# A change to a kernel

A Trainium2 kernel in Tile. Each change is traced through the code before it is run; then its result is given, and at the end why.

## The inputs

From the reference program:

~~~python
kernel_name = 'mk_conv_preact_d4_conv_nchw512_4be8a2'
~~~

The reference program's inputs, by name, type and shape:

~~~text
x: float32 [1, 512, 64, 64]
L0_conv_wq: float32 [512, 512]
L0_conv_wk: float32 [512, 512]
L0_conv_wv: float32 [512, 512]
L0_conv_wo: float32 [512, 512]
L1_conv_w_in: float32 [1024, 512]
L1_conv_b_in: float32 [1024]
L1_conv_dw_w: float32 [896, 1, 7, 7]
L1_conv_dw_b: float32 [896]
L1_conv_pw0_w: float32 [256, 128]
L1_conv_pw0_b: float32 [256]
L1_conv_pw1_w: float32 [512, 256]
L1_conv_pw1_b: float32 [512]
L1_conv_w_out: float32 [512, 512]
L1_conv_b_out: float32 [512]
L2_conv_w_in: float32 [1024, 512]
L2_conv_b_in: float32 [1024]
L2_conv_dw_w: float32 [896, 1, 7, 7]
L2_conv_dw_b: float32 [896]
L2_conv_pw0_w: float32 [256, 128]
L2_conv_pw0_b: float32 [256]
L2_conv_pw1_w: float32 [512, 256]
L2_conv_pw1_b: float32 [512]
L2_conv_w_out: float32 [512, 512]
L2_conv_b_out: float32 [512]
L3_conv_w_qkv: float32 [768, 512, 1, 1]
L3_conv_s_qkv: float32 [768]
L3_conv_b_qkv: float32 [768]
L3_conv_w_dw: float32 [768, 1, 5, 5]
L3_conv_s_dw: float32 [768]
L3_conv_b_dw: float32 [768]
L3_conv_w_pw: float32 [768]
L3_conv_s_pw: float32 [768]
L3_conv_b_pw: float32 [768]
L3_conv_g_norm: float32 [512]
L3_conv_bt_norm: float32 [512]
L3_conv_w_proj: float32 [512, 512, 1, 1]
L3_conv_s_proj: float32 [512]
L3_conv_b_proj: float32 [512]
~~~

## The kernel

This version passes the check below. Parts that the changes do not touch are left out, as marked.

~~~python
import math
from contextlib import ExitStack
import concourse.bass as bass
import concourse.tile as tile
from concourse import mybir
from concourse.bass import ts
from concourse.masks import make_identity
from concourse._compat import with_exitstack
FP = mybir.dt.float32
AF = mybir.ActivationFunctionType
ALU = mybir.AluOpType
AX = mybir.AxisListType
PSUM = bass.MemoryType.PSUM
P = 128
C = 512
NC = C // P
H = W = 64
N = H * W
BLK = 512
NB = N // BLK
ROWS = BLK // W
HEADS = 8
D = C // HEADS
GROUP = 16
GN_EPS = 1e-5
KS = 7
NDW = 7
KS3 = 5
NQKV = 6
L3_EPS = 1e-5
_VECS = []
for _l in ("L1", "L2"):
    _VECS += [
        (f"{_l}_conv_b_in", 8),
        (f"{_l}_conv_dw_b", 7),
        (f"{_l}_conv_pw0_b", 2),
        (f"{_l}_conv_pw1_b", 4),
        (f"{_l}_conv_b_out", 4),
    ]
for _v in ("s_qkv", "b_qkv"):
    _VECS.append((f"L3_conv_{_v}", 6))
for _v in ("g_norm", "bt_norm", "s_proj", "b_proj"):
    _VECS.append((f"L3_conv_{_v}", 4))
_VEC_AT, _at = {}, 0
for _v, _n in _VECS:
    _VEC_AT[_v] = (_at, _n)
    _at += _n
NVEC = _at
class _Form:
    def __init__(self, phy, phx, jy, by, bx, oy, ox):
        self.phy, self.phx, self.jy, self.by, self.bx, self.oy, self.ox = (
            phy, phx, jy, by, bx, oy, ox,
        )
        self.planes = phy * phx
        self.ch = 32 // self.planes
        self.rows, self.w = H // phy, W // phx
        self.half = self.rows // 2
# ... lines 58 to 60 left out
        self.rounds = BLK // self.n
        self.nr = 16 // self.ch
FORM = _Form(2, 4, 2, 2, 3, (-1, -2), (-1, -1, -1, -1))
FORM3 = _Form(4, 4, 2, 1, 2, (0, 0, -1, -1), (0, 0, -1, -1))
def _group_params(nc, small, psum, stats, gmask):
    mv = small.tile([P, NC, 2], FP, tag="gn_mv", name="gn_mv")
    for c in range(NC):
        nc.vector.bn_aggr(mv[:, c, :], stats[:, c, :, :].rearrange("p b s -> p (b s)"))
    ps = psum.tile([P, BLK], FP, tag="mm", name="gn_ps")
    nc.tensor.matmul(ps[:, 0:NC], gmask, mv[:, :, 0], start=True, stop=True)
    mean = small.tile([P, NC], FP, tag="gn_mean", name="gn_mean")
    nc.vector.tensor_copy(mean, ps[:, 0:NC])
    d = small.tile([P, NC], FP, tag="gn_d", name="gn_d")
    nc.vector.tensor_sub(d, mv[:, :, 0], mean)
    nc.vector.tensor_mul(d, d, d)
    nc.vector.tensor_add(d, d, mv[:, :, 1])
    ps = psum.tile([P, BLK], FP, tag="mm", name="gn_ps")
    nc.tensor.matmul(ps[:, 0:NC], gmask, d, start=True, stop=True)
    a = small.tile([P, NC], FP, tag="gn_a", name="gn_a")
    nc.vector.tensor_scalar(a, ps[:, 0:NC], GN_EPS, None, ALU.add)
    s = small.tile([P, NC], FP, tag="gn_s", name="gn_s")
    nc.scalar.activation(s, a, AF.Sqrt)
    r = small.tile([P, NC], FP, tag="gn_r", name="gn_r")
    nc.vector.reciprocal(r, s)
    t = small.tile([P, NC], FP, tag="gn_t", name="gn_t")
    nc.vector.tensor_mul(t, r, r)
    nc.vector.tensor_mul(t, t, a)
    nc.vector.tensor_scalar(t, t, -0.5, 1.5, ALU.mult, ALU.add)
    nc.vector.tensor_mul(r, r, t)
    return mean, r
@with_exitstack
def trunk_kernel(ctx: ExitStack, tc: tile.TileContext, a: dict, out: bass.AP):
    nc = tc.nc
    base = ctx.enter_context(tc.tile_pool(name="base", bufs=1))
    small = ctx.enter_context(tc.tile_pool(name="small", bufs=1))
    X = base.tile([P, NC, N], FP, tag="X", name="X")
# ... lines 97 to 100 left out
    vec = base.tile([P, NVEC], FP, tag="vec", name="vec")
    nc.gpsimd.dma_start(out=vec, in_=a["vecs"])
    def vcol(name, i):
        at, n = _VEC_AT[name]
        return vec[:, at + i : at + i + 1]
    def vall(name):
        at, n = _VEC_AT[name]
        return vec[:, at : at + n]
    ident = base.tile([P, P], FP, tag="ident", name="ident")
    make_identity(nc, ident)
    gmask = base.tile([P, P], FP, tag="gmask", name="gmask")
    nc.gpsimd.memset(gmask, 1.0 / GROUP)
    for cm, step, first in ((1, -GROUP, 0), (-1, GROUP, GROUP - 1)):
# ... lines 114 to 122 left out
    neg2 = base.tile([D, 1], FP, tag="neg2", name="neg2")
    nc.vector.memset(neg2, -2.0)
    def new_stats():
        return small.tile([P, NC, NB, 6], FP, tag="stats", name="stats")
    dram = ctx.enter_context(tc.tile_pool(name="dram", bufs=1, space=bass.MemoryType.DRAM))
    F = [dram.tile([P, FORM.planes, FORM.plane], FP, tag=f"F{i}", name=f"F{i}") for i in range(NDW)]
    F3 = [
        dram.tile([P, FORM3.planes, FORM3.plane], FP, tag=f"G{i}", name=f"G{i}")
# ... lines 131 to 135 left out
def _attention_general(tc, a, X, O, ident, neg2):
    nc = tc.nc
    scale = D ** -0.5
    gain_in = 1.0 / math.sqrt(C)
    KR = 97
    NT = N // P
    QT = BLK // P
    with tc.tile_pool(name="att1", bufs=1) as p1, tc.tile_pool(
        name="att2", bufs=2
    ) as p2, tc.tile_pool(name="pt", bufs=4) as ptp, tc.tile_pool(
        name="ps_s", bufs=4, space=PSUM
    ) as ps_s, tc.tile_pool(name="ps_av", bufs=2, space=PSUM) as ps_av, tc.tile_pool(
        name="ps_mm", bufs=2, space=PSUM
    ) as ps_mm:
        qa = p1.tile([KR, N], FP, tag="qa", name="qa")
        ka = p1.tile([KR, N], FP, tag="ka", name="ka")
# ... lines 152 to 155 left out
        V = p1.tile([P, NT, 3 * D], FP, tag="V", name="V")
        nc.gpsimd.memset(V[:, :, D : 2 * D], 1.0)
        def project(h):
            w = p1.tile([P, NC, P], FP, tag="wqk", name=f"wqk{h}")
            nc.sync.dma_start(out=w, in_=a["L0_wqk"][h])
            for b in range(NB):
                cols = ts(b, BLK)
                ps = ps_mm.tile([P, BLK], FP, tag="mm", name="ps_qk")
                for c in range(NC):
                    nc.tensor.matmul(
                        ps, w[:, c, :], X[:, c, cols], start=(c == 0), stop=(c == NC - 1)
                    )
                nc.scalar.activation(qa[0:D, cols], ps[0:D, :], AF.Copy, scale=2 * scale * gain_in)
                nc.vector.tensor_scalar(ka[0:D, cols], ps[D:P, :], gain_in, None, ALU.mult)
                sq = p2.tile([D, BLK], FP, tag="sq", name="sq")
                nc.scalar.activation(sq, qa[0:D, cols], AF.Square)
                psa = ps_mm.tile([P, BLK], FP, tag="mm", name="ps_a")
                nc.tensor.matmul(psa[0:1, :], neg2, sq, start=True, stop=True)
                nc.vector.tensor_copy(qa[96:97, cols], psa[0:1, :])
                nc.scalar.copy(ka[64:65, cols], psa[0:1, :])
        def values(pair):
            w = p1.tile([P, NC, P], FP, tag="wv", name=f"wv{pair}")
            nc.sync.dma_start(out=w, in_=a["L0_wv"][pair])
            for g in range(NT // QT):
                ps = ps_mm.tile([P, BLK], FP, tag="mm", name="ps_v")
# ... lines 181 to 195 left out
        def largest(b):
            psm = ps_mm.tile([P, BLK], FP, tag="mm", name="ps_m")
            for i in range(QT):
                t = b * QT + i
                mx = p2.tile([P, NB], FP, tag="mx", name="mx")
                for j in range(NB):
                    ps = ps_s.tile([P, BLK], FP, tag="s", name="ps_s1")
# ... lines 203 to 206 left out
                m = p2.tile([P, 1], FP, tag="m", name="m")
# ... lines 208 to 211 left out
        def attend(h, b):
            pair, odd = divmod(h, 2)
            cols = ts(b, BLK)
            av = ps_av.tile([P, BLK], FP, tag="av", name="av")
            pts = {}
            def score(t):
                ps = ps_s.tile([P, BLK], FP, tag="s", name="ps_s2")
                nc.tensor.matmul(ps, ka[:, ts(t, P)], qa[:, cols], start=True, stop=True)
                pts[t] = ptp.tile([P, BLK], FP, tag="pt", name="pt")
                nc.scalar.activation(pts[t], ps, AF.Exp)
# ... lines 222 to 235 left out
            rd = p2.tile([P, BLK], FP, tag="rd", name="rd")
# ... lines 237 to 260 left out
SUM_LOW, SUM_HIGH = 1e-20, 1e30
def _attention_pairs(tc, a, X, QO, gmask, small, new_stats, okay):
    nc = tc.nc
    scale = D ** -0.5
    gain_in = 1.0 / math.sqrt(C)
    NT = N // P
    QT = BLK // P
    AHEAD = 2
    with tc.tile_pool(name="att1", bufs=1) as p1, tc.tile_pool(
        name="att2", bufs=2
    ) as p2, tc.tile_pool(name="att3", bufs=3) as p3, tc.tile_pool(name="pt", bufs=5) as ptp, tc.tile_pool(
        name="ps_s", bufs=3, space=PSUM
    ) as ps_s, tc.tile_pool(name="ps_av", bufs=1, space=PSUM) as ps_av:
        class _Halves:
            def tile(self, shape, dtype, tag, name):
                return ps_s.tile([P, 2 * BLK], FP, tag="s", name=name)[:, 0:BLK]
        ps_mm = _Halves()
        _normalize(tc, X, gmask, small, ps_mm, new_stats)
        halves = p1.tile([P, 2], FP, tag="halves", name="halves")
# ... lines 280 to 282 left out
        ones = p1.tile([P, D], FP, tag="ones", name="ones")
        nc.vector.memset(ones, 1.0)
        good = p1.tile([P, BLK], FP, tag="good", name="good")
        nc.vector.memset(good, 1.0)
        K = p1.tile([P, N], FP, tag="K", name="K")
        V = p1.tile([P, NT, P], FP, tag="V", name="V")
        A = p1.tile([P, NT, 2], FP, tag="A", name="A")
        def project(pair):
            w = p1.tile([P, 3, NC, P], FP, tag="wqkv", name=f"wqkv{pair}")
            nc.sync.dma_start(out=w, in_=a["L0_wqkv"][pair])
            Q = QO[pair]
            psa = ps_mm.tile([P, BLK], FP, tag="mm", name="ps_a")
            for b in range(NB):
                cols = ts(b, BLK)
                for n in range(2):
                    ps = ps_s.tile([P, 2 * BLK], FP, tag="s", name="ps_qk")[:, 0:BLK]
                    for c in range(NC):
                        nc.tensor.matmul(
                            ps, w[:, n, c, :], X[:, c, cols], start=(c == 0), stop=(c == NC - 1)
                        )
                    if n == 0:
                        nc.scalar.activation(Q[:, cols], ps, AF.Copy, scale=2 * scale * gain_in)
                    else:
                        nc.vector.tensor_scalar(K[:, cols], ps, gain_in, None, ALU.mult)
                sq = p3.tile([P, BLK], FP, tag="row", name="sq")
                nc.scalar.activation(sq, Q[:, cols], AF.Square)
                ps = ps_s.tile([P, 2 * BLK], FP, tag="s", name="ps_v")[:, 0:BLK]
                for i in range(QT):
                    for c in range(NC):
                        nc.tensor.matmul(
                            ps[:, ts(i, P)],
                            X[:, c, ts(b * QT + i, P)],
                            w[:, 2, c, :],
                            start=(c == 0),
                            stop=(c == NC - 1),
                        )
                nc.vector.tensor_scalar(
                    V[:, ts(b, QT), :].rearrange("p t d -> p (t d)"), ps, gain_in, None, ALU.mult
                )
                for i in range(QT):
                    t = b * QT + i
                    nc.tensor.matmul(
                        psa[:, 2 * t : 2 * t + 2], sq[:, ts(i, P)], halves, start=True, stop=True
                    )
            nc.vector.tensor_copy(A.rearrange("p t h -> p (t h)"), psa[:, 0 : 2 * NT])
        def scores(pair, b, t):
            cols = ts(b, BLK)
            ps = ps_s.tile([P, 2 * BLK], FP, tag="s", name="ps_s")
            pt = ptp.tile([P, 2 * BLK], FP, tag="pt", name="pt")
# ... lines 332 to 346 left out
        def values(av, t, pt):
            for half in range(2):
                keys = slice(half * D, (half + 1) * D)
                for h in range(2):
                    rows = slice(h * D, (h + 1) * D)
                    nc.tensor.matmul(
                        av[half][rows, :], V[keys, t, rows], pt[keys, ts(h, BLK)],
                        start=(t == 0), stop=(t == NT - 1),
                    )
        def close(pair, b, av, acc):
            ps = ps_mm.tile([P, BLK], FP, tag="mm", name="ps_d")
# ... lines 358 to 361 left out
            rd = p3.tile([P, BLK], FP, tag="row", name="rd")
# ... lines 363 to 368 left out
        for pair in range(HEADS // 2):
            project(pair)
            done = None
            for b in range(NB):
                av = [
                    ps_av.tile([P, BLK], FP, tag=f"av{i}", name=f"av{i}") for i in range(2)
                ]
                acc = p2.tile([P, 2 * BLK], FP, tag="acc", name="acc")
# ... lines 377 to 392 left out
                avs = p3.tile([P, BLK], FP, tag="row", name="avs")
# ... lines 394 to 397 left out
        one = p1.tile([P, 1], FP, tag="one", name="one")
        nc.vector.tensor_reduce(one, good, AX.X, ALU.min)
        ps = ps_mm.tile([P, BLK], FP, tag="mm", name="ps_ok")
        nc.tensor.matmul(ps[0:1, 0:1], one, ones[:, 0:1], start=True, stop=True)
        nc.vector.tensor_scalar(okay, ps[0:1, 0:1], float(P), None, ALU.is_ge)
def _attention(tc, a, X, vcol, ident, gmask, neg2, small, new_stats):
    nc = tc.nc
    gain_out = 1.0 / math.sqrt(C)
    opool = tc.alloc_tile_pool(name="opool", bufs=1, side="right")
    O = [opool.tile([P, N], FP, tag=f"O{i}", name=f"O{i}") for i in range(NC)]
    okay = small.tile([1, 1], mybir.dt.int32, tag="okay", name="okay")
# ... lines 409 to 413 left out
    with tc.tile_pool(name="wo", bufs=1, side="right") as wop, tc.tile_pool(
        name="xin", bufs=2, side="right"
    ) as xinp, tc.tile_pool(name="ps_o", bufs=4, space=PSUM) as ps_o:
        wo = wop.tile([P, NC, C], FP, tag="wo", name="wo")
        nc.scalar.dma_start(out=wo, in_=a["L0_wo"])
        for b in range(NB):
            cols = ts(b, BLK)
            xin = xinp.tile([P, NC, BLK], FP, tag="xin", name="xin")
            for c in range(NC):
                nc.sync.dma_start(out=xin[:, c, :], in_=a["x"][c, :, cols])
            for o in range(NC):
                ps = ps_o.tile([P, BLK], FP, tag="o", name="ps_o")
# ... lines 426 to 435 left out
class _PlaneConv:
    def __init__(self, ctx, tc, form, F, tmp, psum, nl, bufs):
        nc = self.nc = tc.nc
        self.tc, self.f, self.F, self.tmp, self.psum, self.nl = tc, form, F, tmp, psum, nl
        f = form
        sp = ctx.enter_context(tc.tile_pool(name="pcv", bufs=1))
        self.sp3 = ctx.enter_context(tc.tile_pool(name="pcs", bufs=bufs))
        self.pair = 2 if f.n < 256 else 1
        self.out = {}
        for oy in sorted(set(f.oy)):
            for ox in sorted(set(f.ox)):
                for i in range(4 // len(set(f.oy)) // len(set(f.ox))):
                    t = sp.tile(
# ... lines 449 to 452 left out
        self.turned = sp.tile([P, f.n // 32, f.planes, 32], FP, tag="turned", name="turned")
    def matmul(self, *args, **kw):
        self.tc.keep_in_program_order(self.nc.tensor.matmul(*args, **kw))
    def pixels(self, x, k):
        f = self.f
        py, px = divmod(k * self.pair, f.phx)
        v = x.rearrange("p (r y w x) -> p y x r w", r=f.rows, y=f.phy, x=f.phx)
        return v[:, py, px : px + self.pair, :, :]
    def take(self, i, k, fill):
        f = self.f
        py, px = divmod(k * self.pair, f.phx)
# ... lines 464 to 473 left out
    def load(self, i, hf, wT, r):
        nc, f = self.nc, self.f
        nl = self.nl
        w = self.sp3.tile([P, nl, 4, f.by * f.bx, 32], FP, tag="T", name="T")
        nc.sync.dma_start(
            out=w.rearrange("p r g b m -> p r (g b m)"),
            in_=wT[i, r : r + nl].rearrange("r p x -> p r x"),
        )
        run = (f.half + f.by - 1) * f.fw
        S = self.sp3.tile([P, nl, 4, run], FP, tag="S", name="S")
        F = self.F[i]
        chan = f.planes * f.plane
        for j in range(4):
            rho, jy = divmod(j, f.jy)
            src = bass.AP(
                F.tensor,
                F.offset
                + (rho * f.nr + r) * 4 * f.ch * chan
                + (hf * f.half + jy * f.by) * f.fw,
                [[f.plane, 32], [f.ch * chan, 4 * nl], [1, run]],
            )
            nc.sync.dma_start(out=S[ts(j, 32)].rearrange("p r g n -> p (r g) n"), in_=src)
        return w, S
    def conv(self, i, hf, wT, leave, dst):
        nc, f = self.nc, self.f
        for r0 in range(0, f.nr, f.rounds):
            ps = [self.psum.tile([P, BLK], FP, tag="cv", name="ps_cv") for _ in range(2)]
            for r in range(r0, r0 + f.rounds):
                if r % self.nl == 0:
                    w, S = self.load(i, hf, wT, r)
                for b in range(f.by * f.bx):
                    by, bx = divmod(b, f.bx)
                    for rho in range(2):
                        rows = ts(rho, 64)
                        for g in range(4):
                            self.matmul(
                                ps[rho][ts(g, 32), ts(r - r0, f.n)].rearrange(
                                    "p (r w) -> p r w", w=f.w
                                ),
                                w[rows, r % self.nl, g, b, :],
                                S[rows, r % self.nl, g, :].rearrange(
                                    "p (r w) -> p r w", w=f.fw
                                )[:, by : by + f.half, bx : bx + f.w],
                                start=(b == 0),
                                stop=(b == f.by * f.bx - 1),
                            )
            for rho in range(2):
                self.leave(ps[rho], rho * f.nr + r0, leave)
        nb = f.n // 32
        for q in range(4):
            if f.phy == 4:
                out = dst[q].rearrange("p (r w x) -> p x r w", w=f.w, x=f.phx)
                turned = self.turned[:, :, ts(q, f.phx), :]
            else:
                out = dst[q].rearrange("p (r y w x) -> p y x r w", y=f.phy, w=f.w, x=f.phx)
                turned = self.turned[:, ts(q, nb // 4), :, :]
            nc.vector.transpose(out, turned.rearrange("p b l c -> p l b c"))
    def leave(self, ps, v0, leave):
        nc, f = self.nc, self.f
        e = self.tmp.tile([P, BLK], FP, tag="tmp", name="E")
        for r in range(f.rounds):
            leave(e[:, ts(r, f.n)], ps[:, ts(r, f.n)], v0 + r)
        c0 = v0 * f.ch
        nc.vector.transpose(
            self.turned[:, :, :, c0 : c0 + f.rounds * f.ch].rearrange(
                "p b l (r c) -> p r b l c", c=f.ch
            ),
            e.rearrange("p (r b l c) -> p r b l c", r=f.rounds, l=f.planes, c=f.ch),
        )
@with_exitstack
def _gated_convs(ctx, tc, a, X, vcol, gmask, small, new_stats, stats, F):
    nc = tc.nc
    wp = ctx.enter_context(tc.tile_pool(name="cw", bufs=1))
    w2p = ctx.enter_context(tc.tile_pool(name="cw2", bufs=6))
    tmp = ctx.enter_context(tc.tile_pool(name="ctmp", bufs=6))
    hp = ctx.enter_context(tc.tile_pool(name="ch", bufs=24))
    ps_mm = ctx.enter_context(tc.tile_pool(name="ps_mm", bufs=4, space=PSUM))
    ps_cv = ctx.enter_context(tc.tile_pool(name="ps_cv", bufs=4, space=PSUM))
    pc = _PlaneConv(ctx, tc, FORM, F, tmp, ps_cv, 1, 4)
    for layer in ("L1", "L2"):
        pre = f"{layer}_conv_"
        dwb = wp.tile([P, NDW, 2 * FORM.nr], FP, tag="dwb", name=f"dwb_{layer}")
        nc.sync.dma_start(out=dwb, in_=a[f"{layer}_dwb"])
        pw0 = wp.tile([P, 256], FP, tag="pw0", name=f"pw0_{layer}")
        nc.sync.dma_start(out=pw0, in_=a[f"{layer}_pw0"])
        pw1 = wp.tile([P, 2, 512], FP, tag="pw1", name=f"pw1_{layer}")
        nc.sync.dma_start(out=pw1, in_=a[f"{layer}_pw1"])
        def weights(name, i):
            t = w2p.tile([P, NC, P], FP, tag="w", name=f"{name}_{layer}")
            nc.sync.dma_start(out=t, in_=a[f"{layer}_{name}"][i])
            return t
        w_gate = wp.tile([P, NC, P], FP, tag="w_gate", name=f"w_gate_{layer}")
        nc.sync.dma_start(out=w_gate, in_=a[f"{layer}_w_in"][0])
        w_in = [weights("w_in", 1 + i) for i in range(4)]
        mean, rstd = _group_params(nc, small, ps_mm, stats, gmask)
        stats = new_stats()
        def normal(view, shape):
            xn = []
            for c in range(NC):
                t = tmp.tile([P, BLK], FP, tag="tmp", name="xn")
                nc.vector.tensor_scalar(
                    shape(t), view(X[:, c, :]), mean[:, c : c + 1], rstd[:, c : c + 1],
                    ALU.subtract, ALU.mult,
                )
                xn.append(t)
            return xn
        def product(w, hs):
            ps = ps_mm.tile([P, BLK], FP, tag="mm", name="ps")
            for c, h in enumerate(hs):
                pc.matmul(ps, w(c), h, start=(c == 0), stop=(c == len(hs) - 1))
            return ps
        def fused(chunks, k):
            xn = normal(
                lambda x: pc.pixels(x, k)[:, 0],
                lambda t: t.rearrange("p (r w) -> p r w", w=FORM.w),
            )
            for i in chunks:
                ps = product(lambda c: w_in[i][:, c, :], xn)
                pc.take(
                    i, k,
                    lambda dst: nc.scalar.activation(
                        dst[:, 0], ps.rearrange("p (r w) -> p r w", w=FORM.w), AF.Identity,
                        bias=vcol(pre + "b_in", 1 + i),
                    ),
                )
                if k == 7 and len(w_in) < NDW:
                    w_in.append(weights("w_in", 1 + len(w_in)))
        H0, H1, H2 = {}, {}, {}
        def finish(i, hf, d):
            for q in range(4):
                if i == 0:
                    xn = normal(lambda x: x[:, ts(4 * hf + q, BLK)], lambda t: t)
                    ps = product(lambda c: w_gate[:, c, :], xn)
                    bias = vcol(pre + "b_in", 0)
                    H0[q] = d[q]
                elif i < 3:
                    o = i - 1
                    ps = product(lambda c: pw0[:, ts(o, P)], [H0[q]])
                    bias = vcol(pre + "pw0_b", o)
                    H1[o, q] = d[q]
                else:
                    o = i - 3
                    ps = product(lambda c: pw1[:, c, ts(o, P)], [H1[0, q], H1[1, q]])
                    bias = vcol(pre + "pw1_b", o)
                    H2[o, q] = d[q]
                nc.vector.scalar_tensor_tensor(d[q], ps, bias, d[q], ALU.add, ALU.mult)
        def project(b, h2):
            for o in range(NC):
                ps = product(lambda c: w_out[o][:, c, :], h2)
                xs = X[:, o, ts(b, BLK)]
                nc.vector.scalar_tensor_tensor(
                    xs, ps, vcol(pre + "b_out", o), xs, ALU.add, ALU.add
                )
                nc.vector.bn_stats(stats[:, o, b, :], xs)
        made = [(chunks, k) for chunks in ((0, 1), (2, 3), (4, 5), (6,)) for k in range(8)]
        def fill(n):
            for _ in range(n):
                if made:
                    fused(*made.pop(0))
        fill(10)
        then = {0: 3, 1: 5, 2: 5, 3: 9}
        units = [(i, hf) for hf in range(2) for i in range(NDW)]
        last = None
        w_out = []
        waiting = []
        for k, (i, hf) in enumerate(units):
            d = [hp.tile([P, BLK], FP, tag="h", name=f"h{i}") for _ in range(4)]
            pc.conv(
                i, hf, a[f"{layer}_T"],
                lambda out, ps, r: nc.scalar.activation(
                    out, ps, AF.Identity, bias=dwb[:, i, r : r + 1]
                ),
                d,
            )
            if last:
                finish(*last)
                if last[0] == NDW - 1:
                    waiting = [(4 * last[1] + q, [H2[o, q] for o in range(NC)]) for q in range(4)]
            fill(then.get(k, 0))
            if k == 5:
                w_out = [weights("w_out", o) for o in range(NC)]
            if waiting and k > NDW:
                project(*waiting.pop(0))
            last = (i, hf, d)
        finish(*last)
        for q in range(4):
            project(4 + q, [H2[o, q] for o in range(NC)])
    return stats
@with_exitstack
def _linear_attention(ctx, tc, a, X, vcol, vall, ident, gmask, small, stats, F, out):
    nc = tc.nc
    pre = "L3_conv_"
    f = FORM3
    QT = BLK // P
    vcs = 1.0 / N
    lq = ctx.enter_context(tc.tile_pool(name="lq", bufs=1))
    w_proj = lq.tile([P, NC, C], FP, tag="w_proj", name="w_proj")
    nc.scalar.dma_start(out=w_proj, in_=a["L3_w_proj"])
    ksum = small.tile([P, NC, NB], FP, tag="ksum", name="ksum")
    def blocks(x):
        return x.rearrange("p (h r y w) -> p h y r w", h=2, r=f.half, y=f.phy)
    def plane_row(pool, i, hf, py):
        t = pool.tile([P, f.phx, f.half, f.fw], FP, tag="row", name="row")
        at = (hf * f.half - f.oy[py]) * f.fw
        nc.sync.dma_start(
            out=t.rearrange("p x r w -> p x (r w)"),
            in_=F[i][:, py * f.phx : (py + 1) * f.phx, at : at + f.half * f.fw],
        )
        return t
    def positive(dst, t, add):
        d = dst.rearrange("p (r w x) -> p x r w", r=f.half, x=f.phx)
        for x in range(f.phx):
            if x and f.ox[x] == f.ox[x - 1]:
                continue
            n = sum(o == f.ox[x] for o in f.ox)
            nc.vector.tensor_scalar(
                d[:, x : x + n], t[:, x : x + n, :, -f.ox[x] : -f.ox[x] + f.w],
                0.0, add, ALU.max, ALU.add,
            )
    with ExitStack() as st:
        wp = st.enter_context(tc.tile_pool(name="lw", bufs=1))
        w2p = st.enter_context(tc.tile_pool(name="lw2", bufs=4))
        tmp = st.enter_context(tc.tile_pool(name="ltmp", bufs=7))
        rowp = st.enter_context(tc.tile_pool(name="lrow", bufs=2))
        kvp = st.enter_context(tc.tile_pool(name="kv", bufs=33))
        ps_vk = st.enter_context(tc.tile_pool(name="ps_vk", bufs=1, space=PSUM))
        ps_mm = st.enter_context(tc.tile_pool(name="ps_mm", bufs=2, space=PSUM))
        ps_cv = st.enter_context(tc.tile_pool(name="ps_cv", bufs=2, space=PSUM))
        pc = _PlaneConv(st, tc, f, F, tmp, ps_cv, 2, 3)
        def weights(i):
            t = w2p.tile([P, NC, P], FP, tag="w", name="w_qkv")
            nc.sync.dma_start(out=t, in_=a["L3_w_qkv"][i])
            return t
        w_qkv = [weights(i) for i in range(4)]
        nr = 2 * f.nr
        vs = wp.tile([P, 5, NQKV, nr], FP, tag="vecs", name="L3_vecs")
        nc.scalar.dma_start(out=vs, in_=a["L3_vecs"])
        s_dw, b_dw, w_pw, s_pw, b_pw = (vs[:, n] for n in range(5))
        alpha = wp.tile([P, NQKV, nr], FP, tag="alpha", name="alpha")
        beta = wp.tile([P, NQKV, nr], FP, tag="beta", name="beta")
        nc.vector.tensor_mul(beta, w_pw, s_pw)
        nc.vector.tensor_mul(alpha, beta, s_dw)
        nc.vector.tensor_mul(beta, beta, b_dw)
        nc.vector.tensor_add(beta, beta, b_pw)
        eps = wp.tile([P, 1], FP, tag="eps", name="eps")
        nc.vector.memset(eps, L3_EPS)
        mean, rstd = _group_params(nc, small, ps_mm, stats, gmask)
        def product(w, hs):
            ps = ps_mm.tile([P, BLK], FP, tag="mm", name="ps")
            for c, h in enumerate(hs):
                pc.matmul(ps, w(c), h, start=(c == 0), stop=(c == len(hs) - 1))
            return ps
        def fused(p, k):
            xn = []
            for c in range(NC):
                t = tmp.tile([P, BLK], FP, tag="tmp", name="xn")
                nc.vector.tensor_scalar(
                    t.rearrange("p (n r w) -> p n r w", n=2, w=f.w),
                    pc.pixels(X[:, c, :], k),
                    mean[:, c : c + 1],
                    rstd[:, c : c + 1],
                    ALU.subtract,
                    ALU.mult,
                )
                xn.append(t)
            for i in (2 * p, 2 * p + 1):
                ps = product(lambda c: w_qkv[i][:, c, :], xn)
                pc.take(
                    i, k,
                    lambda dst: nc.scalar.activation(
                        dst, ps.rearrange("p (n r w) -> p n r w", n=2, w=f.w), AF.Identity,
                        bias=vcol(pre + "b_qkv", i), scale=vcol(pre + "s_qkv", i),
                    ),
                )
                if k == 7 and len(w_qkv) < NQKV:
                    w_qkv.append(weights(len(w_qkv)))
        made = [(p, k) for p in range(3) for k in range(8)]
        def fill(n):
            for _ in range(n):
                fused(*made.pop(0))
        def conv(i, hf):
            d = [kvp.tile([P, BLK], FP, tag="kv", name=f"agg{i}") for _ in range(4)]
            pc.conv(
                i, hf, a["L3_T"],
                lambda o, ps, r: nc.scalar.activation(
                    o, ps, AF.Relu if i < 2 else AF.Identity,
                    bias=beta[:, i, r : r + 1], scale=alpha[:, i, r : r + 1],
                ),
                d,
            )
            agg[i, hf] = d
        agg = {}
        vkp = [ps_vk.tile([P, C], FP, tag=f"vk{c}", name=f"vkp{c}") for c in range(NC)]
        pbias = small.tile([P, NC], FP, tag="pbias", name="pbias")
        def gather(hf, q):
            b = 4 * hf + q
            ks = []
            for i in range(2):
                t = kvp.tile([P, BLK], FP, tag="kv", name="k")
                positive(t, plane_row(rowp, NC + i, hf, q), 0.0)
                ks.append(t)
            ks += [agg[i, hf][q] for i in range(2)]
            v = [agg[2 + i, hf][q] for i in range(NC)]
            for c in range(NC):
                nc.vector.tensor_reduce(ksum[:, c, b : b + 1], ks[c], AX.X, ALU.add)
            def turn(src, t, name):
                ps = ps_mm.tile([P, BLK], FP, tag="mm", name="ps_t")
                for c in range(NC):
                    tc.keep_in_program_order(
                        nc.tensor.transpose(ps[:, ts(c, P)], src[c][:, ts(t, P)], ident)
                    )
                sb = tmp.tile([P, BLK], FP, tag="tmp", name=name)
                if name == "kT":
                    nc.scalar.activation(sb, ps, AF.Identity, bias=eps[:, 0:1])
                else:
                    nc.vector.tensor_copy(sb, ps)
                return sb
            def part(o):
                ps = product(lambda c: w_proj[:, c, ts(o, P)], v)
                t = tmp.tile([P, BLK], FP, tag="tmp", name="pv")
                nc.scalar.activation(
                    t, ps, AF.Identity, bias=pbias[:, o : o + 1], scale=vcol(pre + "s_proj", o)
                )
                xs = blocks(X[:, o, :])[:, hf, q]
                nc.gpsimd.tensor_tensor(
                    xs, xs, t.rearrange("p (r w) -> p r w", r=f.half), ALU.add
                )
            for t in range(QT):
                kT, vT = turn(ks, t, "kT"), turn(v, t, "vT")
                part(t)
                for c in range(NC):
                    pc.matmul(
                        vkp[c],
                        vT[:, ts(c, P)],
                        kT,
                        start=(b == 0 and t == 0),
                        stop=(b == NB - 1 and t == QT - 1),
                    )
        fill(10)
        conv(0, 0)
        fill(4)
        conv(1, 0)
        fill(4)
        conv(2, 0)
        fill(6)
        ps = ps_mm.tile([P, BLK], FP, tag="mm", name="ps_pb")
        for o in range(NC):
            for c in range(NC):
                pc.matmul(
                    ps[:, o : o + 1],
                    w_proj[:, c, ts(o, P)],
                    vcol(pre + "bt_norm", c),
                    start=(c == 0),
                    stop=(c == NC - 1),
                )
        nc.vector.tensor_mul(pbias, ps[:, 0:NC], vall(pre + "s_proj"))
        nc.vector.tensor_add(pbias, pbias, vall(pre + "b_proj"))
        for i in range(3, NQKV):
            conv(i, 0)
        for q in range(4):
            gather(0, q)
            if q < 3:
                conv(2 * q, 1)
                conv(2 * q + 1, 1)
        for q in range(4):
            gather(1, q)
        vk = []
        for c in range(NC):
            t = kvp.tile([P, BLK], FP, tag="kv", name="vk")
            nc.scalar.activation(t, vkp[c], AF.Copy, scale=vcs)
            vk.append(t)
            nc.vector.tensor_scalar(
                w_proj[:, c, :], w_proj[:, c, :], vcol(pre + "g_norm", c), None, ALU.mult
            )
        ps = []
        for d in range(NC):
            pool, tag = (ps_mm, "mm") if d < 2 else (ps_cv, "cv")
            ps.append(pool.tile([P, BLK], FP, tag=tag, name="ps_M"))
            for c in range(NC):
                pc.matmul(
                    ps[d], vk[c][:, ts(d, P)], w_proj[:, c, :], start=(c == 0), stop=(c == NC - 1)
                )
        M = w_proj
        for d in range(NC):
            nc.scalar.copy(M[:, d, :], ps[d])
    with tc.tile_pool(name="le", bufs=1) as ep, tc.tile_pool(name="lqb", bufs=3) as qp, tc.tile_pool(
        name="lo", bufs=3
    ) as op, tc.tile_pool(name="lrow", bufs=4) as rowp, tc.tile_pool(name="ps_e", bufs=4, space=PSUM) as ps_e, tc.tile_pool(
        name="ps_z", bufs=2, space=PSUM
    ) as ps_z:
        km = ep.tile([P, NC], FP, tag="km", name="km")
        nc.vector.tensor_reduce(km, ksum, AX.X, ALU.add)
        nc.vector.tensor_scalar(km, km, 1.0 / N, L3_EPS, ALU.mult, ALU.add)
        kmb = ep.tile([P, NC, P], FP, tag="kmb", name="kmb")
        nc.vector.tensor_copy(kmb, km.unsqueeze(2).to_broadcast([P, NC, P]))
        for b in range(NB):
            hf, py = divmod(b, f.phy)
            q = qp.tile([P, NC, BLK], FP, tag="q", name="q")
            for d in range(NC):
                positive(q[:, d, :], plane_row(rowp, d, hf, py), L3_EPS)
            psz = ps_z.tile([P, BLK], FP, tag="z", name="ps_z")
# ... lines 875 to 878 left out
            rz = op.tile([P, BLK], FP, tag="rz", name="rz")
            nc.vector.tensor_scalar(rz, psz, L3_EPS, None, ALU.add)
            nc.vector.reciprocal(rz, rz)
            for o in range(NC):
                ps = ps_e.tile([P, BLK], FP, tag="e", name="ps_y")
# ... lines 884 to 887 left out
                y = op.tile([P, BLK], FP, tag="y", name="y")
# ... lines 889 to 895 left out
def kernel(**inputs):
# ... lines 897 to 900 left out
    def chunks(m):
        return m.reshape(m.shape[0] // P, P, *m.shape[1:]).swapaxes(0, 1)
    def cols(v):
        return v.reshape(-1, P).T
    def taps(w, form):
        n, k, _ = w.shape
        f = form
        rows = w.reshape(n // P, 2, f.nr, 4, f.ch, k, k)
        T = np.zeros(
            (n // P, f.nr, 2, f.jy, f.ch, f.planes, 4, f.by, f.bx, f.planes, f.ch), w.dtype
        )
        for jy, pin, by, bx, pout in np.ndindex(f.jy, f.planes, f.by, f.bx, f.planes):
            (py, px), (yo, xo) = divmod(pin, f.phx), divmod(pout, f.phx)
            y = f.phy * (f.by * jy + by + f.oy[py]) + py - yo + k // 2
            x = f.phx * (bx + f.ox[px]) + px - xo + k // 2
            if 0 <= y < k and 0 <= x < k:
                for ch in range(f.ch):
                    T[:, :, :, jy, ch, pin, :, by, bx, pout, ch] = rows[
                        :, :, :, :, ch, y, x
                    ].swapaxes(1, 2)
        return T.reshape(n // P, f.nr, P, -1)
    def order(form):
        f = form
        p = np.arange(P).reshape(2 * f.nr, 4, f.ch)
        return p.transpose(1, 0, 2).reshape(P)
    def permuted(v, orders):
        return np.concatenate([v[P * i : P * (i + 1)][o] for i, o in enumerate(orders)])
    def spread(v, form):
        f = form
        v = v.reshape(-1, 2 * f.nr, 4, f.ch).transpose(2, 3, 0, 1)
        v = np.repeat(v[:, None], f.planes, axis=1)
        return v.reshape(P, -1, 2 * f.nr)
    given = [np.arange(P)] + NDW * [np.argsort(order(FORM))]
    o3, same = order(FORM3), np.arange(P)
    given3 = [same, same, o3, o3, same, same]
    taken3 = [o[o3] for o in given3[2:]]
    orders = {"b_in": given, "s_qkv": given3, "b_qkv": given3, "g_norm": taken3, "bt_norm": taken3}
    def vec(name):
        o = orders.get(name.split("_conv_")[1])
        return permuted(g[name], o) if o else g[name]
    wq, wk, wv = (g[f"L0_conv_w{n}"] for n in "qkv")
    arrays = {
        "x": g["x"].reshape(NC, P, N),
        "vecs": np.concatenate([cols(vec(name)) for name, _ in _VECS], axis=1),
        "L0_wqk": np.stack(
            [
                chunks(np.concatenate([wq[ts_], wk[ts_]], axis=0).T)
                for ts_ in (slice(h * D, (h + 1) * D) for h in range(HEADS))
            ]
        ),
        "L0_wqkv": np.stack(
            [
                np.stack([chunks(w[p * P : (p + 1) * P].T) for w in (wq, wk, wv)], axis=1)
                for p in range(HEADS // 2)
            ]
        ),
        "L0_wv": np.stack([chunks(wv[p * P : (p + 1) * P].T) for p in range(HEADS // 2)]),
        "L0_wo": chunks(g["L0_conv_wo"].T),
        "L3_T": taps(permuted(g["L3_conv_w_dw"][:, 0], given3), FORM3),
        "L3_vecs": np.stack(
            [
                spread(permuted(g[f"L3_conv_{v}"], given3), FORM3)
                for v in ("s_dw", "b_dw", "w_pw", "s_pw", "b_pw")
            ],
            axis=1,
        ),
        "L3_w_proj": chunks(permuted(g["L3_conv_w_proj"].reshape(C, C).T, taken3)),
    }
    w_qkv = chunks(permuted(g["L3_conv_w_qkv"].reshape(768, C), given3).T)
    arrays["L3_w_qkv"] = np.stack([w_qkv[:, :, P * i : P * (i + 1)] for i in range(NQKV)])
    for l in ("L1", "L2"):
        w_in = chunks(permuted(g[f"{l}_conv_w_in"], given).T)
        arrays[f"{l}_w_in"] = np.stack([w_in[:, :, P * i : P * (i + 1)] for i in range(8)])
        arrays[f"{l}_T"] = taps(permuted(g[f"{l}_conv_dw_w"][:, 0], given[1:]), FORM)
        arrays[f"{l}_dwb"] = spread(permuted(g[f"{l}_conv_dw_b"], given[1:]), FORM)
        arrays[f"{l}_pw0"] = g[f"{l}_conv_pw0_w"].T
        arrays[f"{l}_pw1"] = chunks(g[f"{l}_conv_pw1_w"].T)
        w_out = chunks(g[f"{l}_conv_w_out"].T)
        arrays[f"{l}_w_out"] = np.stack([w_out[:, :, P * i : P * (i + 1)] for i in range(NC)])
    arrays = {f"in_{k}_dram": np.ascontiguousarray(v) for k, v in arrays.items()}
    nc = bacc.Bacc("TRN2", target_bir_lowering=False, num_devices=1)
    aps = {
        k[3:-5]: nc.dram_tensor(k, v.shape, mybir.dt.from_np(v.dtype), kind="ExternalInput").ap()
        for k, v in arrays.items()
    }
    out = nc.dram_tensor("out_0_dram", (NC, P, N), FP, kind="ExternalOutput").ap()
    with tile.TileContext(nc) as tc:
        trunk_kernel(tc, aps, out)
    r = run_bass_kernel_spmd(nc, [arrays], core_ids=[0])
    y = r.results[0]["out_0_dram"].reshape(C, 2, 4, H // 8, W)
    return y.transpose(0, 1, 3, 2, 4).reshape(1, C, H, W)
~~~

## The check

Each version is built for the chip and then run in the instruction-level simulator with its race detector on. The run must end, and the outputs must be finite and agree with the reference within bounds. A version can fail by a data race, a semaphore race, a deadlock, NaN or inf, wrong values, a read of memory that it has not written, or a refusal by the build. The simulator fills memory that was never written with NaN and refuses most reads of bytes that still belong to an earlier tile. Tile gives a tile its slot at its first write; tiles of one tag take their slots in the order in which the code first writes them, while other ready work may be reordered; a deadlock over slots is found when the kernel is built.

## Change 1, to the kernel above

~~~diff
--- before.py
+++ after.py
@@ -37,7 +37,7 @@
         (f"{_l}_conv_pw1_b", 4),
         (f"{_l}_conv_b_out", 4),
     ]
-for _v in ("s_qkv", "b_qkv"):
+for _v in ("s_qkv", "b_qkv", "s_dw", "b_dw", "w_pw", "s_pw", "b_pw"):
     _VECS.append((f"L3_conv_{_v}", 6))
 for _v in ("g_norm", "bt_norm", "s_proj", "b_proj"):
     _VECS.append((f"L3_conv_{_v}", 4))
@@ -494,7 +494,7 @@
             )
             nc.sync.dma_start(out=S[ts(j, 32)].rearrange("p r g n -> p (r g) n"), in_=src)
         return w, S
-    def conv(self, i, hf, wT, leave, dst):
+    def conv(self, i, hf, wT, finish, dst):
         nc, f = self.nc, self.f
         for r0 in range(0, f.nr, f.rounds):
             ps = [self.psum.tile([P, BLK], FP, tag="cv", name="ps_cv") for _ in range(2)]
@@ -518,7 +518,17 @@
                                 stop=(b == f.by * f.bx - 1),
                             )
             for rho in range(2):
-                self.leave(ps[rho], rho * f.nr + r0, leave)
+                c0 = (rho * f.nr + r0) * f.ch
+                nc.vector.transpose(
+                    self.turned[:, :, :, c0 : c0 + f.rounds * f.ch].rearrange(
+                        "p b l (r c) -> p r b l c", c=f.ch
+                    ),
+                    ps[rho].rearrange(
+                        "p (r b l c) -> p r b l c", r=f.rounds, l=f.planes, c=f.ch
+                    ),
+                )
+            if r0 == 0:
+                yield
         nb = f.n // 32
         for q in range(4):
             if f.phy == 4:
@@ -528,18 +538,8 @@
                 out = dst[q].rearrange("p (r y w x) -> p y x r w", y=f.phy, w=f.w, x=f.phx)
                 turned = self.turned[:, ts(q, nb // 4), :, :]
             nc.vector.transpose(out, turned.rearrange("p b l c -> p l b c"))
-    def leave(self, ps, v0, leave):
-        nc, f = self.nc, self.f
-        e = self.tmp.tile([P, BLK], FP, tag="tmp", name="E")
-        for r in range(f.rounds):
-            leave(e[:, ts(r, f.n)], ps[:, ts(r, f.n)], v0 + r)
-        c0 = v0 * f.ch
-        nc.vector.transpose(
-            self.turned[:, :, :, c0 : c0 + f.rounds * f.ch].rearrange(
-                "p b l (r c) -> p r b l c", c=f.ch
-            ),
-            e.rearrange("p (r b l c) -> p r b l c", r=f.rounds, l=f.planes, c=f.ch),
-        )
+            finish(dst[q])
+        yield
 @with_exitstack
 def _gated_convs(ctx, tc, a, X, vcol, gmask, small, new_stats, stats, F):
     nc = tc.nc
@@ -552,8 +552,6 @@
     pc = _PlaneConv(ctx, tc, FORM, F, tmp, ps_cv, 1, 4)
     for layer in ("L1", "L2"):
         pre = f"{layer}_conv_"
-        dwb = wp.tile([P, NDW, 2 * FORM.nr], FP, tag="dwb", name=f"dwb_{layer}")
-        nc.sync.dma_start(out=dwb, in_=a[f"{layer}_dwb"])
         pw0 = wp.tile([P, 256], FP, tag="pw0", name=f"pw0_{layer}")
         nc.sync.dma_start(out=pw0, in_=a[f"{layer}_pw0"])
         pw1 = wp.tile([P, 2, 512], FP, tag="pw1", name=f"pw1_{layer}")
@@ -599,8 +597,8 @@
                 if k == 7 and len(w_in) < NDW:
                     w_in.append(weights("w_in", 1 + len(w_in)))
         H0, H1, H2 = {}, {}, {}
-        def finish(i, hf, d):
-            for q in range(4):
+        def finish(i, hf, d, qs):
+            for q in qs:
                 if i == 0:
                     xn = normal(lambda x: x[:, ts(4 * hf + q, BLK)], lambda t: t)
                     ps = product(lambda c: w_gate[:, c, :], xn)
@@ -631,31 +629,28 @@
                 if made:
                     fused(*made.pop(0))
         fill(10)
-        then = {0: 3, 1: 5, 2: 5, 3: 9}
+        then = {0: (2, 2), 1: (2, 2), 2: (2, 2), 3: (3, 3), 4: (2, 2)}
         units = [(i, hf) for hf in range(2) for i in range(NDW)]
         last = None
         w_out = []
         waiting = []
         for k, (i, hf) in enumerate(units):
             d = [hp.tile([P, BLK], FP, tag="h", name=f"h{i}") for _ in range(4)]
-            pc.conv(
-                i, hf, a[f"{layer}_T"],
-                lambda out, ps, r: nc.scalar.activation(
-                    out, ps, AF.Identity, bias=dwb[:, i, r : r + 1]
-                ),
-                d,
-            )
-            if last:
-                finish(*last)
-                if last[0] == NDW - 1:
-                    waiting = [(4 * last[1] + q, [H2[o, q] for o in range(NC)]) for q in range(4)]
-            fill(then.get(k, 0))
+            def bias(t):
+                nc.scalar.activation(t, t, AF.Identity, bias=vcol(pre + "dw_b", i))
+            for part, _ in enumerate(pc.conv(i, hf, a[f"{layer}_T"], bias, d)):
+                if last:
+                    finish(*last, (2 * part, 2 * part + 1))
+                fill(then.get(k, (0, 0))[part])
+                if part == 0 and waiting and k > NDW:
+                    project(*waiting.pop(0))
+            if last and last[0] == NDW - 1:
+                waiting = [(4 * last[1] + q, [H2[o, q] for o in range(NC)]) for q in range(4)]
             if k == 5:
                 w_out = [weights("w_out", o) for o in range(NC)]
-            if waiting and k > NDW:
-                project(*waiting.pop(0))
             last = (i, hf, d)
-        finish(*last)
+        assert not made
+        finish(*last, range(4))
         for q in range(4):
             project(4 + q, [H2[o, q] for o in range(NC)])
     return stats
@@ -705,16 +700,12 @@
             nc.sync.dma_start(out=t, in_=a["L3_w_qkv"][i])
             return t
         w_qkv = [weights(i) for i in range(4)]
-        nr = 2 * f.nr
-        vs = wp.tile([P, 5, NQKV, nr], FP, tag="vecs", name="L3_vecs")
-        nc.scalar.dma_start(out=vs, in_=a["L3_vecs"])
-        s_dw, b_dw, w_pw, s_pw, b_pw = (vs[:, n] for n in range(5))
-        alpha = wp.tile([P, NQKV, nr], FP, tag="alpha", name="alpha")
-        beta = wp.tile([P, NQKV, nr], FP, tag="beta", name="beta")
-        nc.vector.tensor_mul(beta, w_pw, s_pw)
-        nc.vector.tensor_mul(alpha, beta, s_dw)
-        nc.vector.tensor_mul(beta, beta, b_dw)
-        nc.vector.tensor_add(beta, beta, b_pw)
+        alpha = wp.tile([P, NQKV], FP, tag="alpha", name="alpha")
+        beta = wp.tile([P, NQKV], FP, tag="beta", name="beta")
+        nc.vector.tensor_mul(beta, vall(pre + "w_pw"), vall(pre + "s_pw"))
+        nc.vector.tensor_mul(alpha, beta, vall(pre + "s_dw"))
+        nc.vector.tensor_mul(beta, beta, vall(pre + "b_dw"))
+        nc.vector.tensor_add(beta, beta, vall(pre + "b_pw"))
         eps = wp.tile([P, 1], FP, tag="eps", name="eps")
         nc.vector.memset(eps, L3_EPS)
         mean, rstd = _group_params(nc, small, ps_mm, stats, gmask)
@@ -752,16 +743,21 @@
             for _ in range(n):
                 fused(*made.pop(0))
         def conv(i, hf):
-            d = [kvp.tile([P, BLK], FP, tag="kv", name=f"agg{i}") for _ in range(4)]
-            pc.conv(
-                i, hf, a["L3_T"],
-                lambda o, ps, r: nc.scalar.activation(
-                    o, ps, AF.Relu if i < 2 else AF.Identity,
-                    bias=beta[:, i, r : r + 1], scale=alpha[:, i, r : r + 1],
-                ),
-                d,
-            )
-            agg[i, hf] = d
+            agg[i, hf] = [kvp.tile([P, BLK], FP, tag="kv", name=f"agg{i}") for _ in range(4)]
+            def affine(t):
+                nc.scalar.activation(
+                    t, t, AF.Relu if i < 2 else AF.Identity,
+                    bias=beta[:, i : i + 1], scale=alpha[:, i : i + 1],
+                )
+            return pc.conv(i, hf, a["L3_T"], affine, agg[i, hf])
+        def convs(units, between):
+            between = list(between)
+            for u in units:
+                for _ in conv(*u):
+                    if between:
+                        between.pop(0)()
+            for f in between:
+                f()
         agg = {}
         vkp = [ps_vk.tile([P, C], FP, tag=f"vk{c}", name=f"vkp{c}") for c in range(NC)]
         pbias = small.tile([P, NC], FP, tag="pbias", name="pbias")
@@ -798,7 +794,7 @@
                 nc.gpsimd.tensor_tensor(
                     xs, xs, t.rearrange("p (r w) -> p r w", r=f.half), ALU.add
                 )
-            for t in range(QT):
+            def step(t):
                 kT, vT = turn(ks, t, "kT"), turn(v, t, "vT")
                 part(t)
                 for c in range(NC):
@@ -809,13 +805,10 @@
                         start=(b == 0 and t == 0),
                         stop=(b == NB - 1 and t == QT - 1),
                     )
+            return [lambda t=t: step(t) for t in range(QT)]
         fill(10)
-        conv(0, 0)
-        fill(4)
-        conv(1, 0)
-        fill(4)
-        conv(2, 0)
-        fill(6)
+        convs([(0, 0), (1, 0)], [lambda: fill(2)] * 4)
+        convs([(2, 0), (3, 0)], [lambda: fill(2)] * 3)
         ps = ps_mm.tile([P, BLK], FP, tag="mm", name="ps_pb")
         for o in range(NC):
             for c in range(NC):
@@ -828,15 +821,14 @@
                 )
         nc.vector.tensor_mul(pbias, ps[:, 0:NC], vall(pre + "s_proj"))
         nc.vector.tensor_add(pbias, pbias, vall(pre + "b_proj"))
-        for i in range(3, NQKV):
-            conv(i, 0)
+        convs([(4, 0), (5, 0)], [])
         for q in range(4):
-            gather(0, q)
             if q < 3:
-                conv(2 * q, 1)
-                conv(2 * q + 1, 1)
+                convs([(2 * q, 1), (2 * q + 1, 1)], gather(0, q))
+            else:
+                convs([], gather(0, q))
         for q in range(4):
-            gather(1, q)
+            convs([], gather(1, q))
         vk = []
         for c in range(NC):
             t = kvp.tile([P, BLK], FP, tag="kv", name="vk")
@@ -925,16 +917,13 @@
         return p.transpose(1, 0, 2).reshape(P)
     def permuted(v, orders):
         return np.concatenate([v[P * i : P * (i + 1)][o] for i, o in enumerate(orders)])
-    def spread(v, form):
-        f = form
-        v = v.reshape(-1, 2 * f.nr, 4, f.ch).transpose(2, 3, 0, 1)
-        v = np.repeat(v[:, None], f.planes, axis=1)
-        return v.reshape(P, -1, 2 * f.nr)
     given = [np.arange(P)] + NDW * [np.argsort(order(FORM))]
     o3, same = order(FORM3), np.arange(P)
     given3 = [same, same, o3, o3, same, same]
     taken3 = [o[o3] for o in given3[2:]]
-    orders = {"b_in": given, "s_qkv": given3, "b_qkv": given3, "g_norm": taken3, "bt_norm": taken3}
+    agg3 = [o[o3] for o in given3]
+    orders = {v: agg3 for v in ("s_dw", "b_dw", "w_pw", "s_pw", "b_pw")}
+    orders |= {"b_in": given, "s_qkv": given3, "b_qkv": given3, "g_norm": taken3, "bt_norm": taken3}
     def vec(name):
         o = orders.get(name.split("_conv_")[1])
         return permuted(g[name], o) if o else g[name]
@@ -957,13 +946,6 @@
         "L0_wv": np.stack([chunks(wv[p * P : (p + 1) * P].T) for p in range(HEADS // 2)]),
         "L0_wo": chunks(g["L0_conv_wo"].T),
         "L3_T": taps(permuted(g["L3_conv_w_dw"][:, 0], given3), FORM3),
-        "L3_vecs": np.stack(
-            [
-                spread(permuted(g[f"L3_conv_{v}"], given3), FORM3)
-                for v in ("s_dw", "b_dw", "w_pw", "s_pw", "b_pw")
-            ],
-            axis=1,
-        ),
         "L3_w_proj": chunks(permuted(g["L3_conv_w_proj"].reshape(C, C).T, taken3)),
     }
     w_qkv = chunks(permuted(g["L3_conv_w_qkv"].reshape(768, C), given3).T)
@@ -972,7 +954,6 @@
         w_in = chunks(permuted(g[f"{l}_conv_w_in"], given).T)
         arrays[f"{l}_w_in"] = np.stack([w_in[:, :, P * i : P * (i + 1)] for i in range(8)])
         arrays[f"{l}_T"] = taps(permuted(g[f"{l}_conv_dw_w"][:, 0], given[1:]), FORM)
-        arrays[f"{l}_dwb"] = spread(permuted(g[f"{l}_conv_dw_b"], given[1:]), FORM)
         arrays[f"{l}_pw0"] = g[f"{l}_conv_pw0_w"].T
         arrays[f"{l}_pw1"] = chunks(g[f"{l}_conv_pw1_w"].T)
         w_out = chunks(g[f"{l}_conv_w_out"].T)
~~~

### Trace

1. The diff, hunk by hunk.
- `_VECS`: five more L3 vectors of 6 columns, so `vec` is wider by 30 fp32.
- `_PlaneConv.conv`: becomes a generator. It transposes PSUM tag `cv` straight into `turned`, yields after `r0 == 0`, calls `finish(dst[q])`, and yields at the end. `leave` and its `tmp` tile E are gone.
- `_gated_convs`: `dwb` is removed, `finish` takes `qs`, and the `then` pairs, `bias(t)` and `project` calls move (tags `h`, `mm`, `tmp`).
- `_linear_attention`: `alpha` and `beta` become [P, 6]. `convs(units, between)` interleaves work, and `gather` returns four `step` closures (tags `kv`, `mm`, `tmp`, `cv`, `vk*`).
- Host: `agg3` and new `orders`; `spread`, `L3_vecs` and `dwb` are removed.

2. Does each conv yield exactly twice? FORM has ch 4 and nr 4. Here n = half*w = 16*16 = 256, so rounds is 2 and r0 is 0, 2. FORM3 has ch 2, nr 8, half 8, w 16, n 128, rounds 4, so r0 is 0, 4. One yield falls after r0 = 0 and one at the end, which fits `then.get(k, (0, 0))[part]`.

3. Is the new transpose operand legal? It is a VectorE read of fp32 PSUM, written to SBUF. The Trainium skill's PSUM page allows VectorE to read any dtype at element alignment. The 5-D views equal those E had, and `ps[rho]` is [P, 512], the same size as E. Closed.

4. Does the bias after the transposes use the right channel? The columns of `turned` at `c0 = (rho*nr + r0)*ch` become output partitions, and the outer 32-row blocks are g. The vector therefore needs `order` applied. For L1, `given[1:]` is argsort(order), and composed with order it is the identity, so plain `dw_b` is right. For L3, `agg3 = [o[o3] for o in given3]` gives six entries, and the last four equal `taken3`. `vall` returns [P, 6], matching `beta`. Closed by those lines.

5. Do the fills still precede their readers in L1/L2? After `fill(10)`: k=0 gives 14, k=1 18, k=2 22, k=3 28, k=4 32. Conv i=2 needs 16 (18 are there), i=4 needs 24 (28), i=6 needs 32 (32). `assert not made` holds. In L3: 10, then 4 times 2 makes 18 before conv 2 (needs 16), and 3 times 2 makes 24 before conv 4 (needs 24). Closed.

6. Tag `h`, 24 slots. At k=7, H1 holds 8 and the i=3..6 tiles hold 16, total 24. Part 0 runs `finish(6, 0, d, (0, 1))`, whose products are the last readers of four H1 tiles. That leaves 20, and four new d make 24. At k=8, part 1 of k=7 has freed four more (20 live), `project` in part 0 frees four (16), and d adds four (20). It fits. The closures `bias` and `i` are consumed within their own iteration.

7. Tag `kv`, 33 slots, is the next count. `convs([(2 * q, 1), (2 * q + 1, 1)], gather(0, q))` evaluates `gather` first, which writes two k tiles. The remaining readers of its eight tiles (two k, six `agg[.., 0][q]`) are `turn(ks, t, ..)`, `turn(v, t, ..)` and `part(t)` in each `step(t)`. Step 0 comes at the first yield of the first conv, step 1 at its end, step 2 at the middle of the second conv, and step 3 at its end. All eight tiles stay live until step 3.
- Start: six hf=0 convs give 24.
- q=0: k makes 26. Conv (0,1) makes 30. Conv (1,1) d[0..2] makes 33, and d[3] would be the 34th.

8. Is q=0 already stuck? d[3] is first written by `nc.vector.transpose(out, turned...)` and waits for step 3. By then every matmul of conv (1,1) precedes step 3 on TensorE, and its `cv` tiles were drained by transposes written before the d writes. Step 3 needs neither d[3] nor a new kv slot, so other ready work can pass the blocked transpose. After step 3, 34 - 8 = 26 remain. Not stuck.

9. q=1: k makes 28. Conv (2,1) makes 32. Conv (3,1) d[0] makes 33 and d[1] waits. Step 3 again has no matmul ahead of it that depends on the blocked writes. It runs, eight slots go free, and the count settles at 12 (hf=0, q 2 and 3) + 16 (hf=1) = 28.

10. q=2: k makes 30. Conv (4,1) writes d[0], d[1], d[2], reaching 33. d[3] needs a 34th slot. Nothing is free: the twelve hf=0 tiles are read by steps of q=2 or by the later gather(0, 3), the sixteen hf=1 tiles by later gathers, and the two k tiles by step 3 of this gather. So d[3] of the first conv of the pair waits for step 3, which now stands behind the whole of conv (5,1).

11. Can conv (5,1) complete while d[3] of conv (4,1) is blocked? `turned` is one tile of a `bufs=1` pool. The blocked transpose reads `self.turned[:, :, ts(q, f.phx), :]`, planes 12..15. Conv (5,1) after r0=0 writes `self.turned[:, :, :, c0 : ...]`, all 16 planes, which overlaps. That write must follow the blocked read.
- The r0=0 matmuls of conv (5,1) fill the two `cv` tiles (`ps_cv` has `bufs=2`).
- Their only readers are the transposes into `turned`, so neither slot is released.
- The r0=4 matmuls need two fresh `cv` tiles and cannot start.

12. Can step 3 pass those r0=4 matmuls on TensorE? `turn` wraps its transposes in `tc.keep_in_program_order`, and `self.matmul` does the same for conv matmuls. Step 3 is written after them, so its TensorE work is held behind them. The cycle: d[3] of (4,1) waits for step 3's release; step 3 waits for the r0=4 matmuls of (5,1); these wait for a `cv` slot; that waits for the transpose into `turned`; that waits for d[3]'s read of `turned`. No VectorE or ScalarE reordering breaks it.

13. Cross-check of the tally against the old order: each gather ended before the next convs, so counts peaked at 26, 28, 30 and 32 with k tiles added, within 33. The count agrees with the constant `bufs=33`.

14. Remaining places. PSUM is `vk0..3` 4 banks + `mm` 2 + `cv` 2 = 8. In `convs`, the name `f` is local and harms nothing. The group on `vkp[c]` keeps `start=(b == 0 and t == 0)`, and each `step` keeps its own b. `one` and `okay` are untouched.

15. Weighing. The slot cycle at q=2 follows from 33 slots, two `cv` slots, one `turned` tile and a fixed TensorE order, on every schedule. It would be met while the kernel is built, before any value is computed. The left-out lines of `__init__` and `take` add no kv slots. The forecast is a deadlock over slots.

Verdict before the run: it deadlocks (chance of passing: 4 in 100).

### Result

The version deadlocked.

~~~text
DeadlockException: Deadlock detected!
Tile agg4_46580 (needed by I-46777, InstStreamTranspose from kernel.py::540) is waiting for a slot of tag 'kv' of pool 'kv' (bufs=33); all of that tag's slots are held by agg0_44242, agg0_44243, agg0_45637, agg0_45638, agg0_45639, agg0_45640, agg1_44506, agg1_44507, agg1_45865, agg1_45866, agg1_45867, agg1_45868, agg2_44770, agg2_44771, agg2_46107, agg2_46108, agg2_46109, agg2_46110, agg3_45034, agg3_45035, agg3_46335, agg3_46336, agg3_46337, agg3_46338, agg4_45273, agg4_45274, agg4_46577, agg4_46578, agg4_46579, agg5_45449, agg5_45450, k_46563, k_46568.
Tile ps_cv_46917 (needed by I-46926, InstMatmult from kernel.py::455) is waiting for a slot of tag 'cv' of pool 'ps_cv' (bufs=2); all of that tag's slots are held by ps_cv_46809, ps_cv_46810.
Tile row_47152 (needed by I-47153, InstDMACopy from kernel.py::673) is waiting for a slot of tag 'row' (without tag= or offset=, a tile's tag is its name) of pool 'lrow' (bufs=2); all of that tag's slots are held by row_47034, row_47039.
If the tiles on a line above must be live at the same time, raise bufs= for their tag or give some of them another tag.
  line 968, in kernel: with tile.TileContext(nc) as tc:
~~~

## Trying a fix

Steps 10 to 12 found this. `agg4_46580` is the blocked d[3] of conv (4,1); the holders are 31 `agg` tiles plus `k_46563` and `k_46568`. `ps_cv_46917` waits behind `ps_cv_46809` and `ps_cv_46810`. One more kv slot lets conv (4,1) finish.

~~~diff
--- before.py
+++ after.py
@@ -691,5 +691,5 @@
         tmp = st.enter_context(tc.tile_pool(name="ltmp", bufs=7))
         rowp = st.enter_context(tc.tile_pool(name="lrow", bufs=2))
-        kvp = st.enter_context(tc.tile_pool(name="kv", bufs=33))
+        kvp = st.enter_context(tc.tile_pool(name="kv", bufs=34))
         ps_vk = st.enter_context(tc.tile_pool(name="ps_vk", bufs=1, space=PSUM))
         ps_mm = st.enter_context(tc.tile_pool(name="ps_mm", bufs=2, space=PSUM))
~~~

Conv (4,1) then ends at 30 + 4 = 34, so `turned` is read and conv (5,1) can drain both `cv` tiles. Its own d tiles wait for step 3, which needs none of them. The slot adds 2048 bytes per partition; dropping `vs` and shrinking `alpha` and `beta` freed about 2600, against 120 added to `vec`. A wrong value hidden by the failed build remains the main risk. Chance of passing: 90 in 100.

The patched version passed the check.

The run confirms that one more `kv` slot lets the kernel build and pass; it does not test the channel orders or the `h` count alone, and the patched version was not run on a chip. The patch cures the fault and keeps every overlap of change 1. It gives up 2048 bytes per partition, and 34 is an exact fit: conv (5,1)'s four writes still wait for step 3.

## Why change 1 failed

A write may wait for a slot only if the work that frees the slot does not wait, through any chain, for that write. The slot rule comes from the message and the fixed TensorE order from `keep_in_program_order`. Before the change each gather ended before the next convs were written, so no `kv` write waited on work placed behind a later conv.

With 34 slots the writes that wait belong to the second conv of a pair, and step 3 is written before any further conv needs `turned`. The `row` line is likely downstream: later `plane_row` tiles wait for `positive` to get k slots.

On a chip. The build stops while the instructions are being ordered, so no program exists and nothing reaches a chip.

The trace in hindsight. The forecast was right. Steps 10 to 12 decided it and hold. The holders recount to 12 first-half tiles, 19 second-half and 2 k. Step 2 took `n` as half times w, while the line that sets it is left out. The two runs settle the kv wait and its ring. The channel orders of step 4 rest on the printed host code and on the pass of the patched version, which keeps those lines. The `h` count of step 6 also fits the first message, which names no `h` tile as waiting.

To carry over. When a consumer that frees slots is interleaved with producers of the same tag, count live tiles at every producer trip, and check whether the write left waiting blocks, through any chain, the consumer that must free its slot. Here the chain ran through a single scratch tile, two PSUM slots and a kept matmul order.
